# Non-local block followed by two Mamba selective-scan passes over images

A Trainium2 kernel in raw Bass, and a series of changes to it. Each change is traced through the code, then its result is given.

`prologue` prepares packed weights and the output of the non-local block for the first image, `mambas` runs the two selective-scan passes, and `finish` completes the last image. `mambas` loops over 56 tiles of T = 448 positions with 32 steps each; a step covers one 128-channel block and two of the 16 states, so its buffers hold 2 * 448 = 896 columns. Per step ACT writes the exponentials into `decay[g % 2]`, Pool writes the input products into the five-deep ring `dbx`, DVE scans the two, and DVE or Pool multiplies the result by the C rows into the six-deep ring `hc`. PE adds the steps of a block up in `y_ps` with transposing matmuls, ACT copies the sums out, and DVE multiplies them by the gate. These hand-overs are ordered by explicit semaphore counts, with `scans_to` and `so_far` turning step numbers into counts because some DVE steps are done in two halves.

## The inputs

The reference program's inputs, by name, type and shape:

~~~text
x: float32 [4, 256, 56, 56]
L0_conv_w_theta: float32 [128, 256]
L0_conv_b_theta: float32 [128]
L0_conv_w_phi: float32 [128, 256]
L0_conv_b_phi: float32 [128]
L0_conv_w_g: float32 [128, 256]
L0_conv_b_g: float32 [128]
L0_conv_w_rec: float32 [256, 128]
L0_conv_b_rec: float32 [256]
L0_conv_bn_gamma: float32 [256]
L0_conv_bn_beta: float32 [256]
L0_conv_bn_mean: float32 [256]
L0_conv_bn_var: float32 [256]
L1_conv_in_proj_w1: float32 [1024, 256]
L1_conv_conv_w1: float32 [512, 4]
L1_conv_conv_b1: float32 [512]
L1_conv_x_proj_w1: float32 [48, 512]
L1_conv_dt_proj_w1: float32 [512, 16]
L1_conv_dt_proj_b1: float32 [512]
L1_conv_A_log1: float32 [512, 16]
L1_conv_D1: float32 [512]
L1_conv_out_proj_w1: float32 [256, 512]
L1_conv_in_proj_w2: float32 [1024, 256]
L1_conv_conv_w2: float32 [512, 4]
L1_conv_conv_b2: float32 [512]
L1_conv_x_proj_w2: float32 [48, 512]
L1_conv_dt_proj_w2: float32 [512, 16]
L1_conv_dt_proj_b2: float32 [512]
L1_conv_A_log2: float32 [512, 16]
L1_conv_D2: float32 [512]
L1_conv_out_proj_w2: float32 [256, 512]
L1_conv_cat_conv_w: float32 [256, 512]
L1_conv_cat_conv_b: float32 [256]
~~~

## The kernel

This version passes the check below. Parts that the changes do not touch are left out, as marked.

~~~python
from contextlib import ExitStack
import concourse.bass as bass
from concourse import mybir
BATCH, CH, SIDE = 4, 256, 56
NPOS = SIDE * SIDE
CMID = 128
DIN, NST, DTR, DCONV = 512, 16, 16, 4
SEQ, FEAT = SIDE, CH
TSEQ = 8
T = TSEQ * SEQ
TPB = NPOS // T
TILES = BATCH * TPB
DB = DIN // 128
GP = NST // 2
SLOTS = DB * GP
XPM = 2 * NST + DTR
TCH = T // 4
HALF = 128
W_IN, W_OUT, W_XP = 0, 2 * 2 * DIN, 2 * 2 * DIN + DB * FEAT
W_DT = W_XP + DB * XPM
W_CW = W_DT + DIN
W_CB = W_CW + DB * DCONV
W_D = W_CB + DB
W_A = W_D + DB
W_COLS = W_A + DB * NST
KCOLS = 2 * CH + 4
K_REC, K_BTH, K_CAT, K_CST, K_R = 256, 512, 513, 515, 517
J_COLS, J_BIAS = 768, 512
BN_EPS = 1e-5
DT0, JOB_BANK, CHAIN = 32, 3, 17
RESTART, A_TOP = 1e28, -1e-25
fp32 = mybir.dt.float32
ALU, ACT = mybir.AluOpType, mybir.ActivationFunctionType
EXP_SET = "exp_and_others"
SCHEDULE = {
# ... lines 36 to 41 left out
FRONT = ("x0", "x1", "c0", "c1", "x2", "x3", "c2", "c3", "xp", "dt0", "dt1", "dt2", "dt3")
BACK = ("y3", "out0", "out1")
TURN = ("t0", "t1")
SILU_Z_AT, SILU_X_AT, SOFTPLUS_AT = 9, 16, 25
TAKE_Y_AT = {5: 3, 14: 0, 22: 1, 29: 2}
GATE_AT = {8: 3, 14: 0, 24: 1, 30: 2}
DTX_AT, LATE_DTX_AT, RESTART_AT = 30, 7, (31, 12)
PART_FROM, FIN_FROM = TILES + 1, TILES + TPB + 1
FIN_TILES = range(PART_FROM, 2 * TILES)
def fin_of(t):
    return (BATCH - 1, t - PART_FROM, True) if t < FIN_FROM else ((t - FIN_FROM) // TPB, (t - FIN_FROM) % TPB, False)
HERE = (0,)
PLAN = {
# ... lines 55 to 74 left out
JOBS = {(t, place): job for t, jobs in PLAN.items() for place, job in zip("ab", jobs)}
ORDER = sorted(JOBS)
ITEMS = {"gram": 3, "small": 3, "image": 2}
def has(t, name):
    if name[0] in "ab":
        return (t, name[0]) in JOBS and int(name[1]) < ITEMS[JOBS[t, name[0]][0]]
    if name[0] == "t":
        return t + 2 < TILES
    return name[0] != "f" or t in FIN_TILES
def images_before(q):
    return sum(JOBS[k][0] == "image" for k in ORDER[:q])
def due(engine, n):
    return [name for name, at in SCHEDULE.items() if at[engine] == n]
BX_RING, HC_RING = 5, 6
def by_pool(n):
    return n % SLOTS in (1, 4, 6, 10, 14, 17, 20, 22, 26, 27)
POOL_LAG, SUMS_LAG = 5, 4
def halved(n):
    return not by_pool(n) and n % SLOTS not in GATE_AT
def count_to(n, of):
    steps, rest = divmod(max(n + 1, 0), SLOTS)
    return steps * sum(of(k) for k in range(SLOTS)) + sum(of(k) for k in range(rest))
def scans_to(n):
    return count_to(n, lambda k: 1 + halved(k))
def so_far(pool, n):
    return count_to(n, lambda k: (0 if by_pool(k) != pool else 1 + halved(k)))
def view(t, offset, dims, parts=128, first=0):
    row = t.shape[1]
    return bass.AP(tensor=t, offset=first * row + offset, ap=[[row, parts]] + [list(d) for d in dims])
def prologue(nc, a, x_in, w, w_dram, cat_dram, u_img, k_dram, s1_dram, kw_dram, ident):
    PAIRS, RING = 13, 3
    TAIL = NPOS % (2 * HALF)
    W2 = CH + 2
    with ExitStack() as ctx:
        sb = lambda name, cols, parts=128: ctx.enter_context(nc.sbuf_tensor(name, [parts, cols], fp32))
        sem = lambda name: ctx.enter_context(nc.semaphore(name))
        ps = ctx.enter_context(nc.psum_tensor("pro_ps", [128, 8 * 512], fp32))
        bank = lambda i: ps[:, i * 512:(i + 1) * 512]
        s1w, kw = sb("s1w", J_COLS), sb("kw", K_R)
        wpg, pgbias = s1w[:, 0:512], s1w[:, J_BIAS:J_BIAS + 256]
        wtheta, wrec = kw[:, 0:CH], kw[:, K_REC:K_REC + CH]
# ... lines 116 to 134 left out
        ut_ready, ut_taken, u_stored = sem("ut_ready"), sem("ut_taken"), [sem(f"u_stored{o}") for o in range(RING)]
        def upto(eng, signal, count):
            if count > 0:
                eng.wait_ge(signal, count)
# ... lines 139 to 161 left out
        WITH_PAIR = {(0, i): [n] for i, n in zip(range(4, 12), M0)}
# ... lines 163 to 175 left out
        def raws(m):
            n = str(m + 1)
            xp = a["L1_conv_x_proj_w" + n]
            return [(raw_in[m][:, :].rearrange("p (r c) -> p r c", r=8), a["L1_conv_in_proj_w" + n].rearrange("(r p) c -> p r c", p=128)),
                    (raw_out[m][:, :].rearrange("p (r c) -> p r c", r=2), a["L1_conv_out_proj_w" + n].rearrange("(r p) c -> p r c", p=128)),
                    (raw_xp[m][0:2 * NST, :], xp[DTR:DTR + 2 * NST, :]), (raw_xp[m][2 * NST:XPM, :], xp[0:DTR, :]),
                    (raw_dt[m][:, :].rearrange("p (j c) -> p j c", j=DB), a["L1_conv_dt_proj_w" + n].rearrange("(j p) c -> p j c", p=128)),
                    (raw_a[m][:, :].rearrange("p (j c) -> p j c", j=DB), a["L1_conv_A_log" + n].rearrange("(j p) c -> p j c", p=128))]
        def direct(m):
            n = str(m + 1)
            return [(pack[m][:, W_CW:W_CW + DB * DCONV].rearrange("p (j c) -> p j c", j=DB), a["L1_conv_conv_w" + n].rearrange("(j p) c -> p j c", p=128)),
                    (pack[m][:, W_CB:W_CB + DB], a["L1_conv_conv_b" + n].rearrange("(j p) -> p j", p=128)),
                    (pack[m][:, W_D:W_D + DB], a["L1_conv_D" + n].rearrange("(j p) -> p j", p=128)),
                    (pack[m][DT0 + DTR:DT0 + DTR + 1, W_DT:W_DT + DIN], a["L1_conv_dt_proj_b" + n].unsqueeze(0))]
        pieces = [(b, i) for b in HERE for i in range(TPB)]
        image = lambda ap, i: ap.rearrange("(k p) n -> p k n", p=128)[:, :, i * T:(i + 1) * T]
        with nc.Block() as block, nc.allow_non_contiguous_dma(reason="small per-channel vectors"):
            @block.sync
            def _(sp):
                for dst, src in smalls:
                    sp.dma_start(dst, src).then_inc(small_in, 16)
                for dst, src in vectors:
                    sp.dma_start(dst, src).then_inc(vectors_in, 16)
                for dst, src in raws(0):
                    sp.dma_start(dst, src).then_inc(raw_ready[0], 16)
                sp.wait_ge(cleared, 1)
                for m in range(2):
                    for dst, src in direct(m):
                        sp.dma_start(dst, src).then_inc(pack_in, 16)
                sp.dma_start(raw_cat[:, :].rearrange("p (r c) -> p r c", r=2),
                             a["L1_conv_cat_conv_w"].rearrange("(r p) c -> p r c", p=128)).then_inc(cat_in, 16)
                for dst, src in raws(1):
                    sp.dma_start(dst, src).then_inc(raw_ready[1], 16)
                sp.wait_ge(copied, EARLY[-1] + 1)
                sp.wait_ge(chain, CHAIN)
# ... lines 211 to 226 left out
                def norm_root():
                    act.wait_ge(chain, 1)
                    nc.scalar.activation(root[:, 0:W2], bn[:, W2:2 * W2], ACT.Sqrt).then_inc(bn_root, 1)
                def take_piece(q):
                    b, i = pieces[q]
                    upto(act, u_stored[q % RING], 16 * (q // RING))
                    for oc in range(2):
                        act.wait_ge(ut_ready, 2 * q + oc + 1)
                        nc.scalar.activation(uo[q % RING][:, oc * T:(oc + 1) * T], bank(6 + oc)[:, 0:T], ACT.Identity,
                                             bias=kn[b][:, 2 * CH + 2 + oc:2 * CH + 3 + oc]).then_inc(ut_taken, 1)
# ... lines 237 to 254 left out
            def _(pe):
# ... lines 256 to 293 left out
                def make_r(b):
                    pe.wait_ge(k_dve, 3 * b + 1)
                    if b == 0:
                        pe.wait_ge(chain, CHAIN)
                    nc.tensor.matmul(bank(5)[:, 0:CH], mt_sb[:, :], wrec, start=True, stop=True).then_inc(k_pe, 1)
                def make_k(b):
                    pe.wait_ge(k_dve, 3 * b + 2)
# ... lines 301 to 342 left out
            @block.vector
            def _(dve):
                count = [1]
                def link(ins):
                    count[0] += 1
                    ins.then_inc(chain, 1)
                    dve.wait_ge(chain, count[0])
                def normalize():
                    dve.wait_ge(vectors_in, 16 * len(vectors))
                    gamma, var, beta, mean, brec = (bn[:, i * W2:(i + 1) * W2] for i in range(5))
                    r, s = root[:, 0:W2], root[:, W2:2 * W2]
                    nc.vector.tensor_scalar_add(var, var, BN_EPS).then_inc(chain, 1)
                    dve.wait_ge(chain, 1)
                    yield
                    dve.wait_ge(bn_root, 1)
                    yield link(nc.vector.reciprocal(r, r))
                    yield link(nc.vector.tensor_tensor(s, r, r, ALU.mult))
# ... lines 360 to 371 left out
                    link(nc.vector.tensor_copy(cstu, cst[:, CH:CH + 2]))
                    dve.wait_ge(copied, EARLY[-1] + 1)
                    link(nc.vector.tensor_tensor(wrec, wrec, invn[:, 0:CH], ALU.mult))
                    assert count[0] == CHAIN
                steps = normalize()
                def take_turn(n):
                    srcs, rows, cols, dst = jobs[n]
                    dve.wait_ge(turned, n + 1)
                    o = job_bank(n) * 512
                    if n == M0[0]:
                        dve.wait_ge(cleared, 1)
                    nc.vector.tensor_copy(dst, ps[0:rows, o:o + len(srcs) * cols]).then_inc(copied, 1)
                def take_a(m):
                    dve.wait_ge(a_exp, m + 1)
                    nc.vector.tensor_scalar(pack[m][:, W_A:W_A + DB * NST], raw_a[m][:, :], -1.0, A_TOP, ALU.mult, ALU.min).then_inc(a_made, 1)
                def take_pair(b, i):
                    dve.wait_ge(pg_ready, PAIRS * b + i + 1)
                    upto(dve, mt_step, PAIRS * b + i - 1)
                    if i < PAIRS - 1:
                        nc.vector.tensor_tensor(view(pg[(b + i) % 2], 0, [[256, 2], [1, 256]], HALF),
                                                bank((b + i) % 2)[0:HALF, :].rearrange("p (h c) -> p h c", h=2),
                                                view(s1w, J_BIAS, [[0, 2], [1, 256]], HALF), ALU.add).then_inc(pg_taken, 1)
                    else:
                        nc.vector.tensor_tensor(pg[(b + i) % 2][0:TAIL, 0:256], bank((b + i) % 2)[0:TAIL, 0:256],
                                                pgbias[0:TAIL], ALU.add).then_inc(pg_taken, 1)
                def take_r(b):
                    dve.wait_ge(k_pe, 2 * b + 1)
                    nc.vector.tensor_copy(r_sb[:, :], bank(5)[:, 0:CH]).then_inc(k_dve, 1)
                def take_k(b):
                    dve.wait_ge(k_pe, 2 * b + 2)
                    nc.vector.tensor_tensor(kn[b][:, 0:2 * CH], bank(4), id2[:, :], ALU.add)
                    nc.vector.tensor_tensor(kn[b][:, 2 * CH:2 * CH + 2], bank(5)[:, CH:CH + 2], catb, ALU.add)
                    nc.vector.tensor_tensor(kn[b][:, 2 * CH + 2:2 * CH + 4], bank(5)[:, CH:CH + 2], cstu, ALU.add).then_inc(k_dve, 1)
                def first_half(b):
                    for i in range(PAIRS):
# ... lines 407 to 417 left out
                    for _ in steps:
                        pass
                    dve.wait_ge(mt_step, PAIRS * (b + 1))
                    upto(dve, k_pe, 2 * b - 1)
                    nc.vector.tensor_copy(mt_sb[:, :], bank(2)[:, 0:CMID]).then_inc(k_dve, 1)
                for m in range(2):
                    last = nc.vector.memset(pack[m][:, W_DT:W_DT + DIN], 0.0)
                last.then_inc(cleared, 1)
                dve.wait_ge(small_in, 16 * len(smalls))
                for n in EARLY:
                    take_turn(n)
# ... lines 429 to 432 left out
def mambas(nc, w, u_img, u_dram, s1_dram, kw_dram, w_dram, y_dram, bc_dram, x_in, k_dram, cat_dram, part_dram, out, ident):
    with ExitStack() as ctx:
        sb = lambda name, cols, parts=128, dt=fp32: ctx.enter_context(nc.sbuf_tensor(name, [parts, cols], dt))
        sem = lambda name: ctx.enter_context(nc.semaphore(name))
        ps = ctx.enter_context(nc.psum_tensor("mamba_ps", [128, 8 * 512], fp32))
# ... lines 438 to 484 left out
        PRELUDE = [(0, n) for n in TURN + FRONT[:8]] + [(1, n) for n in TURN] + [(0, n) for n in FRONT[8:]]
# ... lines 486 to 495 left out
        class Item:
            def __init__(self, t, name):
                self.c = number[t, name]
                self.slot = self.c % 2
            def ready(self):
                return self.c + 1
            def freed(self):
                return self.c // 2 + 1
            def bank_is_free(self):
                return self.c // 2
        def upto(eng, signal, count):
            if count > 0:
                eng.wait_ge(signal, count)
        first = lambda t: t == 0
        last = lambda t: t == 2 * TILES - 1
        CHANGE = TILES
        halves = lambda t, c: t[:, W_IN:W_IN + 4 * DIN].rearrange("p (k c) -> p k c", k=2)[:, :, c:c + DIN]
        with nc.Block() as block:
            @block.sync
            def _(sp):
                def load_u(t):
                    sp.dma_start(u[t % 2][:, :], u_dram[t % TILES]).then_inc(u_ready[t % 2], 16)
                def load_src(t):
                    b, i, part = fin_of(t)
                    if t == PART_FROM:
                        sp.wait_ge(k_saved, 16 * sum(JOBS[k][0] == "small" for k in ORDER))
                        sp.wait_ge(u_out, 16 * images_before(len(ORDER)))
                    if t > PART_FROM:
# ... lines 524 to 534 left out
                def store_out(t):
                    b, i, part = fin_of(t)
                    for oc in range(2):
                        it = Item(t, f"f{oc}")
                        sp.wait_ge(work_free[it.slot], it.freed())
                    to = part_dram[i] if part else out[b].rearrange("(k p) n -> p k n", p=128)[:, :, i * T:(i + 1) * T]
                    sp.dma_start(to, res[:, :].rearrange("p (k n) -> p k n", k=2)).then_inc(out_stored, 16)
                def spread_bc(t):
# ... lines 543 to 547 left out
                    for g in range(GP):
# ... lines 549 to 553 left out
                        row = flat[(NST + 2 * g) * T:(NST + 2 * g + 2) * T].partition_broadcast(128)
                        sp.dma_start(c_all[:, 2 * g * T:(2 * g + 2) * T], row).then_inc(c_loaded[g], 16)
                def store(t):
                    it = Item(t, "out1")
                    sp.wait_ge(work_free[it.slot], it.freed())
                    sp.dma_start(y_dram[t].rearrange("(c p) f -> p c f", p=TCH),
                                 ytok[:, :].rearrange("p (c f) -> p c f", f=FEAT)).then_inc(y_stored, 16)
                def load_tokens(t):
                    if t > 0:
                        sp.wait_ge(work_ready, Item(t - 1, "t1").ready())
                    if t // TPB not in HERE and t % TPB == 0:
                        sp.wait_ge(u_out, 16 * sum(JOBS[k][0] == "image" and JOBS[k][1] <= t // TPB for k in ORDER))
                    sp.dma_start(utok.rearrange("p (c f) -> p c f", c=4), u_tok[t // TPB, t % TPB]).then_inc(tok_ready, 16)
                def save_u(t):
                    for name in TURN:
                        it = Item(t, name)
                        sp.wait_ge(work_free[it.slot], it.freed())
                    sp.dma_start(u_dram[t], u[t % 2][:, :]).then_inc(u_saved[t % 2], 16)
# ... lines 572 to 610 left out
            def _(pe):
                def take(item):
                    upto(pe, work_free[item.slot], item.bank_is_free())
                    return work[item.slot]
                def in_proj(t, name, c0):
                    b = take(Item(t, name))
                    for k in range(2):
                        ins = nc.tensor.matmul(b[:, 0:T], win(k, c0), u[t % 2][:, k * T:(k + 1) * T], start=(k == 0), stop=(k == 1))
                    ins.then_inc(work_ready, 1)
# ... lines 620 to 630 left out
                def x_proj(t):
                    pe.wait_ge(silu_ready, 2 * t + 1)
                    b = take(Item(t, "xp"))
                    for j in range(DB):
                        ins = nc.tensor.matmul(b[0:XPM, 0:T], w[:, W_XP + j * XPM:W_XP + (j + 1) * XPM], blk(x[t % 2], j),
                                               start=(j == 0), stop=(j == DB - 1))
                    ins.then_inc(work_ready, 1)
                def dt_proj(t, j):
                    if j == 0:
                        it = Item(t, "xp")
                        pe.wait_ge(work_free[it.slot], it.freed())
                    b = take(Item(t, f"dt{j}"))
                    nc.tensor.matmul(b[:, 0:T], w[DT0:DT0 + DTR + 1, W_DT + j * 128:W_DT + (j + 1) * 128], rows[DT0:DT0 + DTR + 1, :],
                                     start=True, stop=True).then_inc(work_ready, 1)
                def front_item(t, name):
                    if name == "x0":
# ... lines 647 to 674 left out
                def turn_back(t, j):
                    pe.wait_ge(ytr_ready, DB * t + j + 1)
                    b = take(Item(t, f"y{j}"))
                    for c in range(4):
                        ins = nc.tensor.matmul(b[:, c * TCH:(c + 1) * TCH], ytr[j % 2][:, c * 128:(c + 1) * 128], ident[0:TCH, 0:TCH],
                                               start=(c == 0), stop=(c == 3), is_transpose=True, skip_group_check=True)
                    ins.then_inc(work_ready, 1)
# ... lines 682 to 761 left out
                def job_item(t, name):
# ... lines 763 to 766 left out
                    if kind == "gram":
                        add_gram(t, name[0], k, i)
                    elif kind == "small":
                        make_small(t, name[0], k)
                    else:
# ... lines 772 to 774 left out
                        it = Item(t, "y3")
                        pe.wait_ge(work_free[it.slot], it.freed())
                    if name[0] == "y":
                        turn_back(t, int(name[1]))
                    else:
                        out_proj(t, int(name[3]))
                def sums(n):
                    t, j, g = n // SLOTS, n // GP % DB, n % GP
                    if g == 0:
                        if j == 0 and t % TILES == 0:
                            pe.wait_ge(skip_ready, t // TILES + 1)
                        upto(pe, ytr_ready, DB * t + j - 1)
                        for c in range(4):
                            nc.tensor.matmul(y_ps[j % 2][:, c * 128:(c + 1) * 128], x[t % 2][:, j * T + c * TCH:j * T + (c + 1) * TCH],
                                             skip[:, j * 128:(j + 1) * 128], start=(c == 0), stop=False, skip_group_check=True)
                    for e in range(2):
                        if e == 0 and by_pool(n):
                            pe.wait_ge(pc_ready, so_far(True, n))
                        elif e == 0 or halved(n):
                            pe.wait_ge(hc_ready, so_far(False, n) - (halved(n) and e == 0))
                        for c in range(4):
                            ins = nc.tensor.matmul(y_ps[j % 2][:, c * 128:(c + 1) * 128], hc[n % HC_RING][:, e * T + c * TCH:e * T + (c + 1) * TCH],
                                                   ident[:, :], start=False, stop=(g == GP - 1 and e == 1), is_transpose=True,
                                                   skip_group_check=True)
                    ins.then_inc(sums_done, 1)
                for t in range(2 * TILES):
                    if first(t):
                        for of, name in PRELUDE:
                            if name in TURN:
                                turn_tokens(of, int(name[1]))
                            else:
                                front_item(of, name)
                        pe.wait_ge(s1_in, 16)
                    for n in range(SLOTS):
                        for name in due(0, n):
                            if name in BACK:
                                if not first(t):
                                    back_item(t - 1, name)
                            elif name in TURN:
                                if has(t, name):
                                    turn_tokens(t + 2, int(name[1]))
                            elif name[0] in "ab":
                                if has(t, name):
                                    job_item(t, name)
                            elif name in FRONT:
                                if not last(t):
                                    front_item(t + 1, name)
                            elif name[0] == "z":
                                if name == "z0" and t == CHANGE:
                                    pe.wait_ge(z_loaded, 16)
                                in_proj(t, name, DIN + int(name[1]) * 128)
                            elif name[0] == "f":
                                if t in FIN_TILES:
                                    fin(t, int(name[1]))
                            else:
                                turn_back(t, int(name[1]))
                        if n >= SUMS_LAG or not first(t):
                            sums(SLOTS * t + n - SUMS_LAG)
                    if last(t):
                        for n in range(SLOTS - SUMS_LAG, SLOTS):
                            sums(SLOTS * t + n)
                        for name in BACK:
                            back_item(t, name)
            @block.scalar
            def _(act):
                def take(item):
                    act.wait_ge(work_ready, item.ready())
                    return work[item.slot]
                def decays(n):
                    t, j, g = n // SLOTS, n // GP % DB, n % GP
                    if g == 0 and j % 2 == 0:
                        act.wait_ge(dt_cut, 2 * t + j // 2 + 1)
                    if n >= 2:
                        if by_pool(n - 2):
                            act.wait_ge(scan_done, scans_to(n - 2))
                        else:
                            act.wait_ge(hc_ready, so_far(False, n - 2))
                    if n == SLOTS * CHANGE:
                        act.wait_ge(a_loaded, 16)
                    for e in range(2):
                        c = j * NST + 2 * g + e
                        scale = w[:, W_A + c:W_A + c + 1] if t < CHANGE else a_next[:, c:c + 1]
                        ins = nc.scalar.activation(decay[g % 2][:, e * T:(e + 1) * T], blk(dt[t % 2], j), ACT.Exp, scale=scale)
                    ins.then_inc(decay_ready, 1)
                def take_front(t, name):
                    it = Item(t, name)
                    j = int(name[-1]) if name != "xp" else 0
                    if name == "xp":
                        b = take(it)
                        nc.scalar.copy(bc_rows, b[0:2 * NST, 0:T]).then_inc(rows_ready, 1)
                        nc.scalar.copy(rows[DT0:DT0 + DTR, :], b[2 * NST:XPM, 0:T]).then_inc(work_free[it.slot], 1)
                    elif name[0] == "x":
                        if j == 0 and t >= 2:
                            act.wait_ge(sums_done, SLOTS * (t - 1) - GP + 1)
                        nc.scalar.copy(blk(x[t % 2], j), take(it)[:, 0:T]).then_inc(work_free[it.slot], 1)
                    elif name[0] == "c":
                        nc.scalar.activation(blk(x[t % 2], j), take(it)[:, 0:T], ACT.Identity,
                                             bias=w[:, W_CB + j:W_CB + j + 1]).then_inc(work_free[it.slot], 1)
                    else:
                        nc.scalar.copy(blk(dt[t % 2], j), take(it)[:, 0:T]).then_inc(work_free[it.slot], 1)
                def take_z(t, j):
                    it = Item(t, f"z{j}")
                    nc.scalar.copy(blk(sz[t % 2], j), take(it)[:, 0:T]).then_inc(work_free[it.slot], 1)
                def cut(t, h):
                    act.wait_ge(dtx_ready, 2 * t + h + 1)
                    nc.scalar.copy(seqs(pair(dt[t % 2], h))[:, :, 0], restart[:, :]).then_inc(dt_cut, 1)
                def load_front():
                    it = Item(CHANGE - 1, "dt3")
                    act.wait_ge(work_free[it.slot], it.freed())
                    act.dma_start(halves(w, 0), halves(w_dram, 0)).then_inc(front_loaded, 16)
                    act.dma_start(w[:, W_XP:W_A], w_dram[:, W_XP:W_A]).then_inc(front_loaded, 16)
                def make_taps(j):
                    if j == 0:
                        act.wait_ge(front_loaded, 32)
                    act.wait_ge(work_ready, Item(CHANGE - 1, f"c{j}").ready())
                    for k in range(j * DCONV, (j + 1) * DCONV):
                        ins = nc.scalar.activation(taps[:, k * 128:(k + 1) * 128], ident[:, :], ACT.Copy, scale=w[:, W_CW + k:W_CW + k + 1])
                    ins.then_inc(taps_ready, 1)
                def make_skip():
                    act.wait_ge(sums_done, SLOTS * (CHANGE - 1) + 3 * GP + 1)
                    for j in range(DB):
                        ins = nc.scalar.activation(skip[:, j * 128:(j + 1) * 128], ident[:, :], ACT.Copy, scale=w[:, W_D + j:W_D + j + 1])
                    ins.then_inc(skip_ready, 1)
                def silu_x(t):
                    it = Item(t, "c3")
                    act.wait_ge(work_free[it.slot], it.freed())
                    nc.scalar.activation(x[t % 2][:, :], x[t % 2][:, :], ACT.Silu).then_inc(silu_ready, 1)
                    nc.scalar.preload_act_table_set(EXP_SET)
                def softplus(t):
                    it = Item(t, "dt3")
                    act.wait_ge(work_free[it.slot], it.freed())
                    nc.scalar.activation(dt[t % 2][:, :], dt[t % 2][:, :], ACT.Softplus).then_inc(softplus_ready, 1)
                    nc.scalar.preload_act_table_set(EXP_SET)
                def silu_z(t):
                    it = Item(t, "z3")
                    act.wait_ge(work_free[it.slot], it.freed())
                    nc.scalar.activation(sz[t % 2][:, :], sz[t % 2][:, :], ACT.Silu).then_inc(silu_ready, 1)
                    nc.scalar.preload_act_table_set(EXP_SET)
                def take_y(t, j):
                    act.wait_ge(sums_done, SLOTS * t + GP * (j + 1))
                    if DB * t + j >= 2:
                        act.wait_ge(work_ready, Item((DB * t + j - 2) // DB, f"y{(j - 2) % DB}").ready())
                    nc.scalar.copy(ytr[j % 2][:, :], y_ps[j % 2]).then_inc(ytr_ready, 1)
                def take_fin(t, oc):
                    if oc == 0:
                        upto(act, out_stored, 16 * (t - PART_FROM))
                    it = Item(t, f"f{oc}")
                    nc.scalar.activation(res[:, oc * T:(oc + 1) * T], take(it)[:, 0:T], ACT.Identity,
                                         bias=now[:, 2 * CH + oc:2 * CH + oc + 1]).then_inc(work_free[it.slot], 1)
                def take_tokens(t, k):
                    if k == 0 and t >= 2:
                        act.wait_ge(u_saved[t % 2], 16 * (t // 2))
                    it = Item(t, f"t{k}")
                    nc.scalar.copy(u[t % 2][:, k * T:(k + 1) * T], take(it)[:, 0:T]).then_inc(work_free[it.slot], 1)
# ... lines 929 to 973 left out
                def take_out(t, i):
                    if i == 0:
                        upto(act, y_stored, 16 * t)
                    it = Item(t, f"out{i}")
                    nc.scalar.copy(ytok[:, i * 512:(i + 1) * 512], take(it)[0:TCH, :]).then_inc(work_free[it.slot], 1)
# ... lines 979 to 981 left out
                for t in range(2 * TILES):
# ... lines 983 to 993 left out
                    for n in range(SLOTS):
# ... lines 995 to 1003 left out
                        if n in TAKE_Y_AT:
                            j = TAKE_Y_AT[n]
                            if j < DB - 1:
                                take_y(t, j)
                            elif not first(t):
                                take_y(t - 1, j)
                        for name in due(1, n):
                            if name in ("out0", "out1"):
                                if not first(t):
                                    take_out(t - 1, int(name[3]))
                            elif name in TURN:
                                if has(t, name):
                                    take_tokens(t + 2, int(name[1]))
                            elif name[0] in "ab":
                                if has(t, name):
                                    take_job(t, name)
                            elif name[0] == "z":
                                take_z(t, int(name[1]))
                            elif name[0] == "f":
                                if t in FIN_TILES:
                                    take_fin(t, int(name[1]))
                            elif name in FRONT and not last(t):
                                take_front(t + 1, name)
                        if n == SILU_Z_AT:
                            silu_z(t)
                        if not last(t):
                            if n == SILU_X_AT:
                                silu_x(t + 1)
                            if n == SOFTPLUS_AT:
                                softplus(t + 1)
                                if t + 1 == CHANGE - 1:
                                    load_front()
                    if last(t):
                        take_y(t, DB - 1)
                        for i in range(2):
                            take_out(t, i)
            @block.vector
            def _(dve):
                def gate(t, j):
                    it = Item(t, f"y{j}")
                    dve.wait_ge(work_ready, it.ready())
                    ins = nc.vector.tensor_tensor(blk(sz[t % 2], j), work[it.slot][:, 0:T], blk(sz[t % 2], j), ALU.mult)
                    ins.then_inc(work_free[it.slot], 1)
                def scan(n):
                    g, parts = n % GP, 2 if halved(n) else 1
                    cols = 2 * T // parts
                    dve.wait_ge(dbx_ready, n + 1)
                    dve.wait_ge(decay_ready, n + 1)
                    if by_pool(n):
                        upto(dve, sums_done, n + 1 - HC_RING)
                    for e in range(parts):
                        first = e * cols
                        h = decay[g % 2][:, first:first + cols]
                        dst = hc[n % HC_RING][:, :] if by_pool(n) else h
                        nc.vector.tensor_tensor_scan(dst, h, dbx[n % BX_RING][:, first:first + cols], 0.0, ALU.mult, ALU.add).then_inc(scan_done, 1)
                def weigh(n):
                    t, g, parts = n // SLOTS, n % GP, 2 if halved(n) else 1
                    cols = 2 * T // parts
                    dve.wait_ge(c_loaded[g], 16 * t + 16)
                    upto(dve, sums_done, n + 1 - HC_RING)
                    for e in range(parts):
                        first = e * cols
                        dve.wait_ge(scan_done, scans_to(n) - (parts - 1 - e))
                        nc.vector.tensor_tensor(hc[n % HC_RING][:, first:first + cols], decay[g % 2][:, first:first + cols],
                                                c_all[:, 2 * g * T + first:2 * g * T + first + cols], ALU.mult).then_inc(hc_ready, 1)
                def make_taps(j):
                    for k in range(j * DCONV, (j + 1) * DCONV):
                        ins = nc.vector.tensor_scalar_mul(taps[:, k * 128:(k + 1) * 128], ident[:, :], w[:, W_CW + k:W_CW + k + 1])
                    ins.then_inc(taps_ready, 1)
                def make_skip():
                    for j in range(DB):
                        ins = nc.vector.tensor_scalar_mul(skip[:, j * 128:(j + 1) * 128], ident[:, :], w[:, W_D + j:W_D + j + 1])
                    ins.then_inc(skip_ready, 1)
                nc.vector.memset(ones[:, :], 1.0).then_inc(ones_set, 1)
                nc.vector.memset(rows[DT0:DT0 + 32, :], 1.0).then_inc(ones_set, 1)
                for t in range(2 * TILES):
                    if first(t):
                        for j in range(DB):
                            make_taps(j)
                        make_skip()
                    for n in range(SLOTS):
                        scan(SLOTS * t + n)
                        if n in GATE_AT:
                            j = GATE_AT[n]
                            if j == 0:
                                dve.wait_ge(silu_ready, 2 * t + 2)
                            if j < DB - 1:
                                gate(t, j)
                            elif not first(t):
                                gate(t - 1, j)
                        if not by_pool(n):
                            weigh(SLOTS * t + n)
                    if last(t):
                        gate(t, DB - 1)
            @block.gpsimd
            def _(pool):
                def make_dtx(t, h):
                    pool.wait_ge(softplus_ready, t + 1)
                    upto(pool, dbx_ready, SLOTS * (t - 1) + 16 * (h + 1))
                    nc.gpsimd.tensor_tensor(pair(dtx, h), pair(dt[t % 2], h), pair(x[t % 2], h), ALU.mult).then_inc(dtx_ready, 1)
                def make_dbx(n):
                    t, j, g = n // SLOTS, n // GP % DB, n % GP
                    if g == 0 and j % 2 == 0:
                        pool.wait_ge(dtx_ready, 2 * t + j // 2 + 1)
                    if j == 0:
                        pool.wait_ge(b_loaded[g], 16 * t + 16)
                    upto(pool, scan_done, scans_to(n - BX_RING))
                    nc.gpsimd.tensor_tensor(view(dbx[n % BX_RING], 0, [[T, 2], [1, T]]), view(dtx, j * T, [[0, 2], [1, T]]),
                                            view(b_all, 2 * g * T, [[T, 2], [1, T]]), ALU.mult).then_inc(dbx_ready, 1)
                def weigh(n):
                    t, g = n // SLOTS, n % GP
                    pool.wait_ge(c_loaded[g], 16 * t + 16)
                    pool.wait_ge(scan_done, scans_to(n))
                    nc.gpsimd.tensor_tensor(hc[n % HC_RING][:, :], hc[n % HC_RING][:, :], c_all[:, 2 * g * T:(2 * g + 2) * T], ALU.mult).then_inc(pc_ready, 1)
                nc.gpsimd.memset(restart[:, :], RESTART).then_inc(restart_set, 1)
                for t in range(2 * TILES):
                    if first(t):
                        make_dtx(t, 0)
                    for n in range(SLOTS):
                        make_dbx(SLOTS * t + n)
                        late = SLOTS * t + n - POOL_LAG
                        if by_pool(late) and (n >= POOL_LAG or not first(t)):
                            weigh(late)
                        if n == LATE_DTX_AT:
                            make_dtx(t, 1)
                        if not last(t) and n == DTX_AT:
                            make_dtx(t + 1, 0)
                    if last(t):
                        for n in range(SLOTS - POOL_LAG, SLOTS):
                            if by_pool(n):
                                weigh(SLOTS * t + n)
def finish(nc, x_in, y_dram, k_dram, cat_dram, part_dram, out):
    last, left = BATCH - 1, fin_of(2 * TILES)
    with ExitStack() as ctx:
        sb = lambda name, cols: ctx.enter_context(nc.sbuf_tensor(name, [128, cols], fp32))
        sem = lambda name: ctx.enter_context(nc.semaphore(name))
        ps = ctx.enter_context(nc.psum_tensor("fin_ps", [128, 8 * 512], fp32))
# ... lines 1141 to 1147 left out
        y_img = y_dram.rearrange("(m b t) n f -> m b (t n f)", m=2, b=BATCH).rearrange("m b (k p n) -> m b p k n", k=2, p=128)
        piece = lambda ap, i: ap[:, :, i * T:(i + 1) * T]
        image = lambda ap: ap.rearrange("(k p) n -> p k n", p=128)
        halves = lambda t: t[:, :].rearrange("p (k n) -> p k n", k=2)
        out_bank = lambda i, oc: ps[:, ((i % 3) * 2 + oc) * 512:((i % 3) * 2 + oc) * 512 + T]
        whole_bank = lambda oc: ps[:, (6 + oc) * 512:(6 + oc) * 512 + T]
        with nc.Block() as block:
            @block.sync
            def _(sp):
                sp.dma_start(cat_t[:, :], cat_dram).then_inc(fixed, 16)
                for i in range(TPB):
                    sp.dma_start(halves(y1[i]), piece(y_img[1][last], i)).then_inc(y1_ready[i], 16)
                for i in range(TPB):
                    sp.wait_ge(taken, i + 1)
                    sp.dma_start(piece(image(out[last]), i), halves(part[i])).then_inc(stored, 16)
                sp.wait_ge(stored, 16 * TPB)
# ... lines 1164 to 1201 left out
            @block.vector
            def _(dve):
                for i in range(TPB):
                    dve.wait_ge(part_ready[i], 16)
                    dve.wait_ge(made, i + 1)
                    for oc in range(2):
                        h = part[i][:, oc * T:(oc + 1) * T]
                        ins = nc.vector.tensor_tensor(h, out_bank(i, oc), h, ALU.add)
                    ins.then_inc(taken, 1)
def build(nc, a, out):
    x_in = a["x"].rearrange("b c h w -> b c (h w)")
    out = out.rearrange("b c h w -> b c (h w)")
    w_dram = nc.dram_tensor("w_scratch", [128, W_COLS], fp32).ap()
    cat_dram = nc.dram_tensor("cat_scratch", [128, 4 * CH], fp32).ap()
    u_img = nc.dram_tensor("u_image", [BATCH, CH, NPOS], fp32).ap()
    u_dram = nc.dram_tensor("u_scratch", [TILES, 128, 2 * T], fp32).ap()
    s1_dram = nc.dram_tensor("s1_scratch", [128, J_COLS], fp32).ap()
    kw_dram = nc.dram_tensor("kw_scratch", [128, K_R], fp32).ap()
    k_dram = nc.dram_tensor("k_scratch", [BATCH, 128, KCOLS], fp32).ap()
    y_dram = nc.dram_tensor("y_scratch", [2 * TILES, T, FEAT], fp32).ap()
    part_dram = nc.dram_tensor("part_scratch", [TPB, 128, 2, T], fp32).ap()
    bc_dram = nc.dram_tensor("bc_scratch", [2, 2 * NST, T], fp32).ap()
    with ExitStack() as ctx:
        ident = ctx.enter_context(nc.sbuf_tensor("ident", [128, 128], fp32))
        w = ctx.enter_context(nc.sbuf_tensor("w", [128, W_COLS], fp32))
# ... lines 1227 to 1229 left out
_INS = ["x"] + ["L0_conv_" + n for n in ("w_theta", "b_theta", "w_phi", "b_phi", "w_g", "b_g", "w_rec", "b_rec", "bn_gamma",
# ... lines 1231 to 1233 left out
def kernel(**inputs):
# ... lines 1235 to 1240 left out
    aps = {n: nc.dram_tensor(f"in_{n}", v.shape, mybir.dt.from_np(v.dtype), kind="ExternalInput").ap() for n, v in arrays.items()}
    out = nc.dram_tensor("out_0", (BATCH, CH, SIDE, SIDE), fp32, kind="ExternalOutput").ap()
# ... lines 1243 to 1246 left out
~~~

## The check

Each version is built for the chip and then run in the instruction-level simulator with its race detector on. The run must end, and the outputs must be finite and agree with the reference within bounds. A version can fail by a data race (a PSUM bank conflict among them), a semaphore race, a deadlock, NaN or inf, wrong values, a read of memory that it has not written, or a refusal by the build. The simulator fills memory that was never written with NaN and refuses most reads of bytes that still belong to an earlier tile.

## Change 1, to the kernel above

~~~diff
--- before.py
+++ after.py
@@ -787,11 +787,11 @@
                         for c in range(4):
                             nc.tensor.matmul(y_ps[j % 2][:, c * 128:(c + 1) * 128], x[t % 2][:, j * T + c * TCH:j * T + (c + 1) * TCH],
                                              skip[:, j * 128:(j + 1) * 128], start=(c == 0), stop=False, skip_group_check=True)
+                    if by_pool(n):
+                        pe.wait_ge(pc_ready, so_far(True, n))
+                    else:
+                        pe.wait_ge(hc_ready, so_far(False, n))
                     for e in range(2):
-                        if e == 0 and by_pool(n):
-                            pe.wait_ge(pc_ready, so_far(True, n))
-                        elif e == 0 or halved(n):
-                            pe.wait_ge(hc_ready, so_far(False, n) - (halved(n) and e == 0))
                         for c in range(4):
                             ins = nc.tensor.matmul(y_ps[j % 2][:, c * 128:(c + 1) * 128], hc[n % HC_RING][:, e * T + c * TCH:e * T + (c + 1) * TCH],
                                                    ident[:, :], start=False, stop=(g == GP - 1 and e == 1), is_transpose=True,
~~~

The change makes `sums` on the tensor engine wait once for the full `pc_ready` or `hc_ready` count of step `n`, before either half, instead of half by half. Two things are to be checked: whether `so_far(False, n)` is reached only after both halves of `hc[n % HC_RING]` are written, and whether `weigh` can reach that count without needing the `sums_done` of step `n`.

In DVE's `weigh`, each `tensor_tensor` into `hc[n % HC_RING]` carries `.then_inc(hc_ready, 1)`. A halved step adds 2, for columns 0-447 and 448-895, and any other DVE step adds 1. `so_far(False, n)` adds the same `1 + halved(k)`: 2 through step 0, and 11 through step 8 (steps 0, 2, 3, 5, 7 halved, step 8 whole). The Trainium skill's PSUM page states that VectorE's queue is strict FIFO and that an engine-attached update fires on completion. The full count therefore stands only after both halves of step `n` are written. A Pool step writes all 896 columns in one instruction with one `pc_ready`.

DVE's `weigh` waits with `upto(dve, sums_done, n + 1 - HC_RING)`, which is `n - 5`, the sums through step `n - 6`. A Pool step has the same bound in `scan`. Between the two old waits PE issued only four transposes without an increment; `ins.then_inc(sums_done, 1)` follows the loop over `e` and already needed the full count. Waiting earlier withholds no signal from another engine, so no circle can form.

Verdict: it passes the check.

Result: the version passed the check.

## Change 2, to the kernel above

~~~diff
--- before.py
+++ after.py
@@ -1107,7 +1107,7 @@
                         pool.wait_ge(dtx_ready, 2 * t + j // 2 + 1)
                     if j == 0:
                         pool.wait_ge(b_loaded[g], 16 * t + 16)
-                    upto(pool, scan_done, scans_to(n - BX_RING))
+                    upto(pool, scan_done, n + 1 - BX_RING)
                     nc.gpsimd.tensor_tensor(view(dbx[n % BX_RING], 0, [[T, 2], [1, T]]), view(dtx, j * T, [[0, 2], [1, T]]),
                                             view(b_all, 2 * g * T, [[T, 2], [1, T]]), ALU.mult).then_inc(dbx_ready, 1)
                 def weigh(n):
~~~

The change makes `make_dbx` wait for `scan_done` to reach `n + 1 - BX_RING` in place of `scans_to(n - BX_RING)`. Two things are to be checked: whether that `scan_done` value implies that every scan of step `n - BX_RING` has read `dbx[n % BX_RING]`, and whether Pool's other waits, such as those in its `weigh`, keep `make_dbx` behind that scan.

`scan` issues one `tensor_tensor_scan` per part, and each carries `.then_inc(scan_done, 1)`. Step 0 is neither in the tuple of `by_pool` nor a key of `GATE_AT`, so it is halved: its first scan reads columns 0-447 of `dbx[0]`, its second columns 448-895, and only the second brings `scan_done` to 2. At step 5 `make_dbx` comes back to `dbx[5 % 5]` and writes all 896 columns. Its wait is now 5 + 1 - 5 = 1, where `scans_to(0)` is 2. The value 1 covers the first half alone.

On Pool, tile 0 begins with `make_dtx(t, 0)` and then `make_dbx` for steps 0 to 4, whose `scan_done` counts are zero or negative and are skipped by `upto`. At step 5 `make_dbx` precedes the test of `late`, which is 0 and not a Pool step. The first `weigh` is that of step 1, issued in slot 6 with a wait for 3, behind the write in question. The remaining waits, on `softplus_ready`, `dtx_ready` and `b_loaded[g]`, count no scan. Pool may overwrite columns 448-895 of `dbx[0]` while the second scan of step 0 reads them.

Verdict: it fails with a data race.

Result: the version failed with a data race.

~~~text
RaceCondition: Single-core race (core 0)
WRITE(dbx0) without proper synchronization with prior op READ(dbx0) which is DVE instruction #101, but this WRITE is only synchronized with DVE instructions through #100.
Prior Instruction I-39103 : DVE TensorScalarPtr out=[dt.float32@mamba_ps_set+448:[[4096, 128], [1, 448]]] in=[dt.float32@mamba_ps_set+448:[[4096, 128], [1, 448]], 0, dt.float32@dbx0_set+448:[[896, 128], [1, 448]]] op0=AluOpType.mult reverse0=False op1=AluOpType.add reverse1=False apply_transpose=False is_tensor_scalar_addr=False is_scalar_tensor_tensor=True is_tensor_tensor_scan=True negate_second_output=False  update:S[scan_done]++1
[cut]
~~~

## Change 3, on top of change 1

~~~diff
--- before.py
+++ after.py
@@ -88,16 +88,12 @@
 BX_RING, HC_RING = 5, 6
 def by_pool(n):
     return n % SLOTS in (1, 4, 6, 10, 14, 17, 20, 22, 26, 27)
+POOL_SLOTS = sum(by_pool(n) for n in range(SLOTS))
+DVE_SLOTS = SLOTS - POOL_SLOTS
 POOL_LAG, SUMS_LAG = 5, 4
-def halved(n):
-    return not by_pool(n) and n % SLOTS not in GATE_AT
-def count_to(n, of):
-    steps, rest = divmod(max(n + 1, 0), SLOTS)
-    return steps * sum(of(k) for k in range(SLOTS)) + sum(of(k) for k in range(rest))
-def scans_to(n):
-    return count_to(n, lambda k: 1 + halved(k))
 def so_far(pool, n):
-    return count_to(n, lambda k: (0 if by_pool(k) != pool else 1 + halved(k)))
+    steps, rest = divmod(n + 1, SLOTS)
+    return steps * (POOL_SLOTS if pool else DVE_SLOTS) + sum(by_pool(k) == pool for k in range(rest))
 def view(t, offset, dims, parts=128, first=0):
     row = t.shape[1]
     return bass.AP(tensor=t, offset=first * row + offset, ap=[[row, parts]] + [list(d) for d in dims])
@@ -846,7 +842,7 @@
                         act.wait_ge(dt_cut, 2 * t + j // 2 + 1)
                     if n >= 2:
                         if by_pool(n - 2):
-                            act.wait_ge(scan_done, scans_to(n - 2))
+                            act.wait_ge(scan_done, n - 1)
                         else:
                             act.wait_ge(hc_ready, so_far(False, n - 2))
                     if n == SLOTS * CHANGE:
@@ -855,7 +851,7 @@
                         c = j * NST + 2 * g + e
                         scale = w[:, W_A + c:W_A + c + 1] if t < CHANGE else a_next[:, c:c + 1]
                         ins = nc.scalar.activation(decay[g % 2][:, e * T:(e + 1) * T], blk(dt[t % 2], j), ACT.Exp, scale=scale)
-                    ins.then_inc(decay_ready, 1)
+                        ins.then_inc(decay_ready, 1)
                 def take_front(t, name):
                     it = Item(t, name)
                     j = int(name[-1]) if name != "xp" else 0
@@ -1045,27 +1041,20 @@
                     ins = nc.vector.tensor_tensor(blk(sz[t % 2], j), work[it.slot][:, 0:T], blk(sz[t % 2], j), ALU.mult)
                     ins.then_inc(work_free[it.slot], 1)
                 def scan(n):
-                    g, parts = n % GP, 2 if halved(n) else 1
-                    cols = 2 * T // parts
+                    g = n % GP
+                    h = decay[g % 2]
+                    dve.wait_ge(decay_ready, n + 1)
                     dve.wait_ge(dbx_ready, n + 1)
-                    dve.wait_ge(decay_ready, n + 1)
                     if by_pool(n):
                         upto(dve, sums_done, n + 1 - HC_RING)
-                    for e in range(parts):
-                        first = e * cols
-                        h = decay[g % 2][:, first:first + cols]
-                        dst = hc[n % HC_RING][:, :] if by_pool(n) else h
-                        nc.vector.tensor_tensor_scan(dst, h, dbx[n % BX_RING][:, first:first + cols], 0.0, ALU.mult, ALU.add).then_inc(scan_done, 1)
+                    dst = hc[n % HC_RING][:, :] if by_pool(n) else h
+                    nc.vector.tensor_tensor_scan(dst, h, dbx[n % BX_RING][:, :], 0.0, ALU.mult, ALU.add).then_inc(scan_done, 1)
                 def weigh(n):
-                    t, g, parts = n // SLOTS, n % GP, 2 if halved(n) else 1
-                    cols = 2 * T // parts
+                    t, g = n // SLOTS, n % GP
                     dve.wait_ge(c_loaded[g], 16 * t + 16)
                     upto(dve, sums_done, n + 1 - HC_RING)
-                    for e in range(parts):
-                        first = e * cols
-                        dve.wait_ge(scan_done, scans_to(n) - (parts - 1 - e))
-                        nc.vector.tensor_tensor(hc[n % HC_RING][:, first:first + cols], decay[g % 2][:, first:first + cols],
-                                                c_all[:, 2 * g * T + first:2 * g * T + first + cols], ALU.mult).then_inc(hc_ready, 1)
+                    dve.wait_ge(scan_done, n + 1)
+                    nc.vector.tensor_tensor(hc[n % HC_RING][:, :], decay[g % 2], c_all[:, 2 * g * T:(2 * g + 2) * T], ALU.mult).then_inc(hc_ready, 1)
                 def make_taps(j):
                     for k in range(j * DCONV, (j + 1) * DCONV):
                         ins = nc.vector.tensor_scalar_mul(taps[:, k * 128:(k + 1) * 128], ident[:, :], w[:, W_CW + k:W_CW + k + 1])
@@ -1107,13 +1096,13 @@
                         pool.wait_ge(dtx_ready, 2 * t + j // 2 + 1)
                     if j == 0:
                         pool.wait_ge(b_loaded[g], 16 * t + 16)
-                    upto(pool, scan_done, scans_to(n - BX_RING))
+                    upto(pool, scan_done, n + 1 - BX_RING)
                     nc.gpsimd.tensor_tensor(view(dbx[n % BX_RING], 0, [[T, 2], [1, T]]), view(dtx, j * T, [[0, 2], [1, T]]),
                                             view(b_all, 2 * g * T, [[T, 2], [1, T]]), ALU.mult).then_inc(dbx_ready, 1)
                 def weigh(n):
                     t, g = n // SLOTS, n % GP
                     pool.wait_ge(c_loaded[g], 16 * t + 16)
-                    pool.wait_ge(scan_done, scans_to(n))
+                    pool.wait_ge(scan_done, n + 1)
                     nc.gpsimd.tensor_tensor(hc[n % HC_RING][:, :], hc[n % HC_RING][:, :], c_all[:, 2 * g * T:(2 * g + 2) * T], ALU.mult).then_inc(pc_ready, 1)
                 nc.gpsimd.memset(restart[:, :], RESTART).then_inc(restart_set, 1)
                 for t in range(2 * TILES):
~~~

The change replaces the halved scans and weighings by one instruction per step, recounts their semaphores, and moves the `decay_ready` increment inside the loop over `e` in `decays`. Two things are to be checked: whether every wait on `scan_done` and `hc_ready` matches one increment per step, and whether `decay_ready` at `n + 1` implies that both halves of `decay[g % 2]` are written.

`scan` now issues one instruction, so `scan_done` stands at `n + 1` after step `n`. Its readers agree: `n - 1` in `decays` for step `n - 2`, `n + 1 - BX_RING` in `make_dbx` for step `n - 5`, and `n + 1` in both versions of `weigh`. `hc_ready` rises once per DVE step, 22 of 32, and `so_far` counts the same 22. The first place holds.

In `decays` the line `ins.then_inc(decay_ready, 1)` now stands inside `for e in range(2)`, so a step adds 2. `scan` still waits `dve.wait_ge(decay_ready, n + 1)`, which is 1 for step 0. ACT's first `Exp` writes columns 0-447 of `decay[0]` and brings the count to 1; the second, for columns 448-895, may still be writing. DVE's other wait, `dbx_ready` at 1, comes from `make_dbx(0)`, which waits on `dtx_ready` and `b_loaded[g]` and on no decay.

The scan then reads all 896 columns of `h = decay[g % 2]` and writes them back in place, unordered against ACT's second write. Step 1 is looser still, since step 0 alone supplies its count of 2, but step 0 stands first in DVE's queue.

Verdict: it fails with a data race.

Result: the version failed with a data race.

~~~text
PsumBankConflict: PSUM bank conflict (core 0): DVE READ(mamba_ps) and the earlier Activation WRITE(mamba_ps) both use PSUM bank 0, partitions 0-31, and nothing orders them: the earlier instruction is Activation instruction #45 and engine DVE is only synchronized with Activation instructions through #44. Two engines may not access one 2048-byte PSUM bank within the same 32-partition quadrant at the same time, reads included and whether or not their bytes overlap (here partitions 0-127 on Activation and 0-127 on DVE): the bank is one single-ported RAM per partition and the hardware does not arbitrate. On trn2 the NEFF runs to completion and NRT reports TRAINIUM_NC_ERROR_TYPE_PSUM_COLLISION (NRT_EXEC_COMPLETED_WITH_ERR, code 1004), a colliding read can return corrupted data and a colliding Activation or DVE write is mostly dropped; measured for every pairing of a PE write, an Activation read or write and a DVE read or write in one block, clean across quadrants and across banks. Order the two with a semaphore wait, or put them on different banks. (neuron-cc's scheduler fences such pairs, in a pass concourse does not run; Tile serializes the accesses to each PSUM bank.)
[cut]
~~~
